# A change to a kernel

A Trainium2 kernel in raw Bass. Each change is traced through the code before it is run; then its result is given, and at the end why.

## The inputs

From the reference program:

~~~python
kernel_name = 'mk_sandwich_d1_jaxref_r8_4d51bd'
~~~

The reference program's inputs, by name, type and shape:

~~~text
L0_attn_x: float32 [4, 512, 128]
L0_attn_Wq: float32 [128, 128]
L0_attn_Wk: float32 [128, 128]
L0_attn_Wv: float32 [128, 128]
L0_attn_Wo: float32 [128, 128]
L0_ffn_w_ln1: float32 [128]
L0_ffn_Wq: float32 [128, 1024]
L0_ffn_Wkva: float32 [128, 48]
L0_ffn_Wkvb: float32 [16, 512]
L0_ffn_Wo: float32 [1024, 128]
L0_ffn_w_ln2: float32 [128]
L0_ffn_Wgate: float32 [128, 8]
L0_ffn_expert_bias: float32 [8]
L0_ffn_Wg: float32 [8, 128, 64]
L0_ffn_Wu: float32 [8, 128, 64]
L0_ffn_Wd: float32 [8, 64, 128]
L0_ffn_sWg: float32 [1, 128, 64]
L0_ffn_sWu: float32 [1, 128, 64]
L0_ffn_sWd: float32 [1, 64, 128]
~~~

## The kernel

This version passes the check below. Parts that the changes do not touch are left out, as marked.

~~~python
from contextlib import ExitStack
import concourse.bass as bass
from concourse import mybir
F32 = mybir.dt.float32
F32R = mybir.dt.float32r
BF16 = mybir.dt.bfloat16
ALU = mybir.AluOpType
ACT = mybir.ActivationFunctionType
AX = mybir.AxisListType
P = 128
B, T, C = 4, 512, 128
NT = T // P
H = 16
G, HG = 4, 4
D1 = C // H
NOPE, ROPE, LAT = 32, 32, 16
D2 = NOPE + ROPE
DK2 = LAT + ROPE
# ... lines 19 to 24 stand in the diff
UNITS = 10
# ... lines 26 to 30 left out
def first_group(layer, b):
# ... lines 32 to 41 stand in the diff
                 ("combT", 0), ("pairB", 0), ("pairA", 1), ("pairB", 1), ("pairA", 2), ("pairB", 2), ("pairA", 3),
# ... lines 43 to 61 stand in the diff
                ((8, 2), "ropeB", 3), ((8, 3), "load2", 0), ((9, 0), "load2", 1), ((9, 1), "load2", 2),
                ((9, 2), "load2", 3))
# ... lines 64 to 76 stand in the diff
                ((17, 3), "ropeA", 3), ((18, 0), "ropeB", 3), ((21, 0), "load2", 0), ((22, 0), "load2", 1),
                ((23, 0), "load2", 2), ((24, 0), "load2", 3))
    plan += row(0, ((20, 0), "experts_in", 0))
    plan += row(0, ((18, 1), "o2T", 0), ((18, 2), "o2y", 0), ((18, 3), "rms2", 0), ((20, 1), "x3T", 0), ((20, 2), "logit", 0),
# ... lines 81 to 87 stand in the diff
                ((24, 2), "ropeA", 3), ((24, 3), "ropeB", 3), ((25, 0), "load2", 0), ((26, 0), "load2", 1),
# ... lines 89 to 92 left out
    return sorted(plan, key=lambda e: (e[0], e[1]))
# ... lines 94 to 101 stand in the diff
BANK0, NORM0, JOB0, TILE0, TURN_OF = {}, {}, {}, {}, []
_n = [0, 0, 0, 0]
for _, _, _stage, _b, _part in BESIDE:
    BANK0[_stage, _b, _part], NORM0[_stage, _b], JOB0[_stage, _b, _part], TILE0[_stage, _b] = _n
# ... lines 106 to 109 left out
for _, _, _stage, _b, _part in BESIDE:
# ... lines 111 to 113 left out
for _, _, _stage, _b, _ in BESIDE:
# ... lines 115 to 117 left out
def block_program(nc, x, wqkv, wo1, wkva, wq_nope, wq_rope, wkvb, wo2, ln1w, ln2w, wgate, gbias, wgu, wgu_s, wd,
                  wd_s, ident, masks, rope1, ropek, ropeq, rank, expert_rows, out):
    with ExitStack() as ctx:
        def sb(name, shape, dt=F32):
            return ctx.enter_context(nc.sbuf_tensor(name, shape, dt))
        def sem(name):
            return ctx.enter_context(nc.semaphore(name))
        wqkv_sb = sb("wqkv_sb", [P, 5, C])
# ... lines 126 to 134 left out
        ident_sb = sb("ident_sb", [P, P])
        identb = sb("identb", [P, P], BF16)
        maskb = sb("maskb", [P, 2, P], BF16)
        rope1_sb = sb("rope1_sb", [P, 2, T])
        ropek_sb = sb("ropek_sb", [P, 2, T])
        ropeq_sb = sb("ropeq_sb", [P, 2, T])
        rank_sb = sb("rank_sb", [P, NT, E])
        erow = sb("erow", [P, 4, P], F32R)
        half = sb("half", [P, NT])
# ... lines 144 to 154 stand in the diff
        vc = sb("vc", [P, NT, C])
        QS1 = sb("QS1", [P, H, T], BF16)
        KS1 = sb("KS1", [P, H, T], BF16)
        V1 = sb("V1", [P, NT, H, 32])
        QC = sb("QC", [P, 2, 2, T], F32R)
        QS2 = sb("QS2", [P, H, T], F32R)
        K1 = sb("K1", [P, 2, T], F32R)
        K2 = sb("K2", [P, 2, T], F32R)
        V2 = sb("V2", [P, 2, NT, 32])
# ... lines 164 to 174 left out
        mx = sb("mx", [P, NT])
        CT = sb("CT", [P, T], F32R)[:]
# ... lines 177 to 180 left out
        masks_sb = pc_flat[:, 0:2 * P].rearrange("p (a b) -> p a b", a=2)
# ... lines 182 to 185 left out
        HH = q_flat[:, 0:5 * T].rearrange("p (n t) -> p n t", t=T)
# ... lines 187 to 189 left out
        y_c = k_flat[:, 0:T].rearrange("p (t c) -> p t c", t=NT)
# ... lines 191 to 196 left out
        lg, probs, eq, key, s1, s2, comb = (gates[:, k] for k in range(7))
        room1 = sb("room1", [P, 4 * T])
        qp = room1[:, 0:3 * T // 2].bitcast(BF16).rearrange("p (a t) -> p a t", a=3)
        kp = room1[:, 3 * T // 2:3 * T].bitcast(BF16).rearrange("p (a t) -> p a t", a=3)
        xT1 = room1[:, 3 * T:4 * T]
        ON2 = room1[:, 0:2 * T].rearrange("p (t c) -> p t c", t=NT)
        hres = [sb("hres0", [P, NT, C])[:], room1[:, 3 * T:4 * T].rearrange("p (t c) -> p t c", t=NT),
                room1[:, 2 * T:3 * T].rearrange("p (t c) -> p t c", t=NT),
                k_flat[:, T:2 * T].rearrange("p (t c) -> p t c", t=NT)]
        scr_q = nc.dram_tensor("scr_q", [B, 3, P, T], BF16, kind="Internal")
        scr_k = nc.dram_tensor("scr_k", [B, 5, P, T], BF16, kind="Internal")
# ... lines 208 to 217 stand in the diff
        st_ready, exp_done = sem("st_ready"), sem("exp_done")
# ... lines 219 to 226 stand in the diff
        high1, middle1, rest1, low1 = sem("high1"), sem("middle1"), sem("rest1"), sem("low1")
        stored1 = sem("stored1")
        stack1_in = [sem(f"stack1_in{g}") for g in range(G)]
        vc_ready, v1_ready, v2_ready = sem("vc_ready"), sem("v1_ready"), sem("v2_ready")
        k_high, k_low = sem("k_high"), sem("k_low")
        ont_ready, y_ready = sem("ont_ready"), sem("y_ready")
        q_high, q_low = sem("q_high"), sem("q_low")
        q_stored = [sem("q_stored0"), sem("q_stored1")]
        stack2_in = [sem(f"stack2_in{g}") for g in range(G)]
        gate_in, gate_exp, comb_ready, ct_high, ct_low = (sem("gate_in"), sem("gate_exp"), sem("comb_ready"),
# ... lines 237 to 249 stand in the diff
                    if n >= -2:
# ... lines 251 to 255 left out
        @block.sync
# ... lines 257 to 265 stand in the diff
                g = m % G
                sp.wait_ge(m_copied, m + 1)
# ... lines 268 to 270 left out
                else:
                    sp.dma_start(QS2[MROW:MROW + 2, HG * g:HG * g + HG, :].bitcast(F32),
                                 MP[0:2 * HG, m % 2, :]).then_inc(m_stacked[g], 16)
            def ln1(b, _):
                if b == 0:
# ... lines 276 to 289 stand in the diff
                for a in range(3):
                    sp.dma_start(QS1[24 * a:24 * a + 24, heads, :],
                                 scr_q[b].rearrange("a (d h) t -> (a d) h t", h=H)[:, heads, :]).then_inc(stack1_in[g], 16)
# ... lines 293 to 296 left out
                def _(b, part):
                    c = QTILE[stage, b, part]
                    sp.wait_ge(q_low, c + 1)
                    tile = part if stage == "qabs" else 2 + part
                    sp.dma_start(scr_2[b, tile].rearrange("a p t -> p a t"), QC[:, c % 2, :, :].bitcast(F32))\
                      .then_inc(q_stored[c % 2], 16)
                return _
            def load2(b, g):
                tiles = [QTILE["qabs", b, 0], QTILE["qabs", b, 1], QTILE["ropeB", b, g]]
# ... lines 306 to 312 stand in the diff
                for a in range(2):
# ... lines 314 to 323 left out
            def fin(b, _):
                sp.wait_ge(out_ready, b + 1)
                sp.dma_start(out_seq[b], xs[b][:]).then_inc(out_sent, 16)
# ... lines 327 to 330 left out
        def _(pe):
# ... lines 332 to 392 left out
                mm.then_inc(o_turned, 1)
# ... lines 394 to 399 stand in the diff
                        pe.wait_ge(stack2_in[m % G], 96 * (SEQ[m] + 1))
# ... lines 401 to 414 left out
            def turnmax(n, _):
# ... lines 416 to 424 left out
                mm.then_inc(bank_full, 1)
# ... lines 426 to 431 stand in the diff
                        mm = pe.transpose(dst[:, P * t:P * t + P], xn[:, t, :], ident_sb[:])
                    mm.then_inc(bank_full, 1)
                return _
# ... lines 435 to 440 stand in the diff
            def k1(b, _):
# ... lines 442 to 470 left out
                def _(b, part):
                    pe.wait_ge(ont_ready, ready(b))
                    dst = bank(BANK0[stage, b, 0])
                    for t in range(NT):
                        for a, w in enumerate(weights):
                            mm = pe.matmul(dst[:, P * t:P * t + P], ONT[:, a, P * t:P * t + P], w, start=(a == 0),
                                           stop=(a == len(weights) - 1))
                    mm.then_inc(bank_full, 1)
# ... lines 479 to 526 left out
            def y3(b, _):
                pe.wait_ge(h_ready, 5 * (b + 1))
                dst = bank(BANK0["y3", b, 0])
                for t in range(NT):
                    pe.matmul(dst[:, P * t:P * t + P], HH[0:I, 4, P * t:P * t + P], wds_sb, start=True, stop=False)
                    for k in range(4):
# ... lines 533 to 540 stand in the diff
                qabs=qabs, ropeA=ropeA, o2T=o2T,
# ... lines 542 to 544 left out
        def _(act):
            def main(n, hh):
                if 0 <= n < NG:
                    h = HG * (n % G) + hh
                    u = n * UNITS + 5 * (hh // 2) + 2 * (hh % 2)
                    scale = (D1 if LAYER[n] == 1 else D2) ** -0.5
# ... lines 551 to 557 stand in the diff
                           .then_inc(exp_done, 1)
# ... lines 559 to 567 left out
            def full(u):
                act.wait_ge(bank_full, u + 1)
                return ps[:, SIDE + u % 2, :]
# ... lines 571 to 580 left out
                act.sem_inc(bank_read[BANK0["turnmax", m, 0] % 2], 1)
            def take(stage, dst, ready, scale=1.0):
                def _(b, part):
                    src = full(BANK0[stage, b, part])
                    act.activation(dst, src, ACT.Copy, scale=scale).then_inc(ready, 1)
                    act.wait_ge(ready, b + 1)
                    act.sem_inc(bank_read[BANK0[stage, b, part] % 2], 1)
                return _
            def parts1(b, _):
                for k, (stage, parts) in enumerate((("q1", qp), ("k1", kp))):
# ... lines 591 to 598 stand in the diff
                    act.activation(parts[:, 1, :], terms[:, j % 2, 0, :], ACT.Copy).then_inc(middle1, 1)
# ... lines 600 to 605 left out
                act.sem_inc(bank_read[BANK0["v1", b, 0] % 2], 1)
            def turned(stage):
                def _(b, part):
                    for a in range(TAKES[stage][0]):
                        u = BANK0[stage, b, 0] + a
                        src = full(u)
                        act.activation(ONT[:, a, :], src, ACT.Copy).then_inc(ont_ready, 1)
                        act.wait_ge(ont_ready, ONT_AFTER[stage, b] - TAKES[stage][0] + a + 1)
                        act.sem_inc(bank_read[u % 2], 1)
                return _
            def kst2(b, _):
                j = JOB0["kst", b, 0]
                act.wait_ge(whole_ready, j + 1)
# ... lines 619 to 632 stand in the diff
                act.sem_inc(bank_read[BANK0["latv", b, 0] % 2], 1)
# ... lines 634 to 641 left out
            def ropeB(b, part):
# ... lines 643 to 645 left out
                act.activation(QC[:, c % 2, 0, :], whole[:, j % 2, :], ACT.Copy).then_inc(q_high, 1)
# ... lines 647 to 652 stand in the diff
            def tanh(stage):
                def _(b, part):
                    k = 5 * b + (0 if stage == "shared" else part + 1)
                    rows = I if stage == "shared" else P
                    src = full(BANK0[stage, b, part])
                    if k >= 2:
# ... lines 659 to 678 stand in the diff
                    pool.wait_ge(terms_ready, j + 1)
                    pool.tensor_tensor(whole[:, j % 2, :], terms[:, j % 2, 0, :], terms[:, j % 2, 1, :], ALU.add)\
                        .then_inc(whole_ready, 1)
                return _
            def parts1(b, _):
                for k, (stage, parts) in enumerate((("q1", qp), ("k1", kp))):
# ... lines 685 to 690 stand in the diff
                    pool.tensor_tensor(parts[:, 2, :], terms[:, j, 0, :], parts[:, 1, :], ALU.subtract).then_inc(low1, 1)
                    pool.wait_ge(low1, 2 * b + k + 1)
# ... lines 693 to 698 left out
            def ropeB(b, part):
# ... lines 700 to 703 left out
                pool.tensor_tensor(QC[:, c % 2, 1, :], whole[:, j, :], QC[:, c % 2, 0, :].bitcast(F32), ALU.subtract)\
# ... lines 705 to 720 stand in the diff
            def step(ins):
                steps[0] += 1
                ins.then_inc(dve_step, 1)
# ... lines 724 to 745 stand in the diff
            def reduce_fill(n, k, src, dst):
# ... lines 747 to 776 left out
            def divide(n):
# ... lines 778 to 780 left out
                if n % G == 0 and SEQ[n]:
# ... lines 782 to 788 stand in the diff
                   .then_inc(on_ready, 1)
            def main(n, hh):
                if hh == 0 and 2 <= n <= NG + 1:
                    divide(n - 2)
                if n + 2 < NG:
                    maxima(n + 2, hh)
# ... lines 795 to 811 stand in the diff
                    if j >= 2:
# ... lines 813 to 818 stand in the diff
                    dve.sem_inc(terms_ready, 1)
                return _
# ... lines 821 to 828 left out
            def wturn(b, _):
                u = BANK0["wturn", 0, 0]
# ... lines 831 to 860 stand in the diff
                dve.tensor_tensor(K2[0:2 * DK2, b % 2, :], whole[0:2 * DK2, j % 2, :],
                                  K1[0:2 * DK2, b % 2, :].bitcast(F32), ALU.subtract).then_inc(k_low, 1)
# ... lines 863 to 873 left out
            def o2y(b, _):
                u = BANK0["o2y", b, 0]
                dve.tensor_tensor(hres[b], hres[b], full(u).rearrange("p (t c) -> p t c", t=NT), ALU.add)\
# ... lines 877 to 889 stand in the diff
                u = BANK0["logit", b, 0]
                dve.tensor_tensor(lg, full(u)[:, 0:NT * E].rearrange("p (t e) -> p t e", t=NT),
                                  gbias_sb[:].unsqueeze(1).to_broadcast([P, NT, E]), ALU.add).then_inc(bank_read[u % 2], 1)
# ... lines 893 to 914 stand in the diff
                dve.tensor_tensor(CT[32:32 + E, :], full(u)[0:E, :], CT[0:E, :].bitcast(F32), ALU.subtract)\
# ... lines 916 to 918 left out
            def gate(stage):
                def _(b, part):
                    u = BANK0[stage, b, part]
                    k = 5 * b + (0 if stage == "shared" else part + 1)
                    rows, row = (I, 4) if stage == "shared" else (P, part)
                    dve.wait_ge(tanh_ready, k + 1)
                    dve.scalar_tensor_tensor(out=gs[0:rows, :], in0=sg[0:rows, k % 2, :], scalar=1.0,
                                             in1=full(u)[0:rows, :], op0=ALU.add, op1=ALU.mult).then_inc(gated, 1)
                    dve.wait_ge(gated, k + 1)
                    dve.sem_inc(bank_read[u % 2], 1)
                    last = dve.scalar_tensor_tensor(out=HH[0:rows, row, :], in0=gs[0:rows, :], scalar=0.5,
                                                    in1=full(u + 1)[0:rows, :], op0=ALU.mult, op1=ALU.mult)
                    last.then_inc(bank_read[(u + 1) % 2], 1)
                    if stage == "shared":
                        dve.wait_ge(bank_read[(u + 1) % 2], (u + 1) // 2 + 1)
                        dve.sem_inc(h_ready, 1)
                return _
            def pairB(b, part):
# ... lines 937 to 939 left out
                dve.tensor_tensor(HH[:, part, :], HH[:, part, :], full(u), ALU.mult).then_inc(h_ready, 1)
                dve.wait_ge(h_ready, 5 * b + part + 2)
# ... lines 942 to 972 stand in the diff
    masks = np.stack([k_above_q, k_above_q.T], axis=1)
# ... lines 974 to 980 left out
    rope1 = np.stack([cos1[d % half1], np.where(d < half1, -1, 1)[:, None].astype(np.float32) * sin1[d % half1]], axis=1)
    rope1 = np.repeat(rope1, H, axis=0)
# ... lines 983 to 994 left out
    return dict(ident=ident, masks=masks, rope1=rope1, ropek=ropek, ropeq=ropeq, rank=rank, expert_rows=rows)
# ... lines 996 to 1000 left out
    wqkv = np.stack([wq[plain1].T, wq[turned1].T, wk[plain1].T, wk[turned1].T, a["L0_attn_Wv"].T], axis=1)
    kva = a["L0_ffn_Wkva"]
    zeros = np.zeros((C, P - 2 * DK2), kva.dtype)
    turned = np.arange(ROPE) ^ 1
# ... lines 1005 to 1030 left out
~~~

## The check

Each version is built for the chip and then run in the instruction-level simulator with its race detector on. The run must end, and the outputs must be finite and agree with the reference within bounds. A version can fail by a data race, a semaphore race, a deadlock, NaN or inf, wrong values, a read of memory that it has not written, or a refusal by the build. The simulator fills memory that was never written with NaN and refuses most reads of bytes that still belong to an earlier tile.

## Change 1, to the kernel above

~~~diff
--- before.py
+++ after.py
@@ -19,6 +19,7 @@
 E, I = 8, 64
 EPS = 1e-5
 MROW = 96
+TWO_ONES = 1.0 + 0x3F80 / 2.0 ** 23
 NEG = -1e30
 FILLS = 11
 VALUES_AT = ((0, 1), (1, 0), (1, 2), (2, 0))
@@ -32,10 +33,15 @@
     return G * PHASES.index((layer, b))
 def beside():
     def prep1(b, at):
-        names = (("ln1", 0), ("ln1n", 0), ("x1T", 0), ("q1", 0), ("k1", 0), ("parts1", 0), ("store1", 0))
-        return [(*slot, name, b, part) for slot, (name, part) in zip(at, names)]
+        names = ("ln1", "ln1n", "x1T", "q1", "k1", "parts1", "parts1b", "store1")
+        return [(*slot, name, b, 0) for slot, name in zip((*at, at[-1]), names)]
     def row(b, *stages):
-        return [(n, h, name, b, part) for (n, h), name, part in stages]
+        out = []
+        for (n, h), name, part in stages:
+            out.append((n, h, name, b, part))
+            if name in ("o1y", "lna", "route"):
+                out.append((*divmod(HG * n + h + 1, HG), name + "2", b, part))
+        return out
     def experts(b, n, tight):
         k = 4 * n
         order = [("o2T", 0), ("o2y", 0), ("rms2", 0), ("x3T", 0), ("logit", 0), ("shared", 0), ("pairA", 0), ("route", 0),
@@ -43,19 +49,21 @@
                  ("pairB", 3), ("y3", 0), ("fin", 0)]
         slots = ((1, 2, 3, 4, 5, 5, 6, 6, 7, 8, 8, 9, 9, 10, 10, 11, 12, 13) if tight else
                  (1, 2, 3, 4, 5, 6, 7, 7, 8, 9, 10, 11, 12, 13, 14, 15, 16, 17))
-        return [((k + s) // 4, (k + s) % 4, name, b, part) for s, (name, part) in zip(slots, order)]
+        return row(b, *((divmod(k + s, HG), name, part) for s, (name, part) in zip(slots, order)))
     plan = [(n - 1, 1, "turnmax", n, 0) for n in range(NG)]
     pre = -3
-    plan += [(pre, 0, name, 0, 0) for name in ("ln1", "ln1n", "x1T", "q1", "k1", "parts1", "v1", "v1c", "store1")]
+    plan += [(pre, 0, name, 0, 0) for name in ("ln1", "ln1n", "consts", "x1T", "q1", "k1", "parts1", "parts1b", "v1",
+                                                 "v1c", "store1")]
     plan += [(pre, 0, "load1", 0, g) for g in range(G)]
     plan += prep1(1, ((-2, 0), (-2, 1), (-2, 2), (-2, 3), (-1, 0), (-1, 2), (-1, 3)))
     plan += row(1, ((-1, 1), "v1", 0), ((4, 2), "v1c", 0))
     plan += [(1 + g, 0, "load1", 1, g) for g in range(G)]
     plan += row(0, ((0, 2), "wprod", 0), ((0, 3), "wturn", 0))
+    plan += [(part // HG, part % HG, "clear2", 0, part) for part in range(G + 1)]
     plan += prep1(2, ((1, 1), (1, 2), (1, 3), (2, 1), (2, 2), (2, 3), (3, 1)))
     plan += row(2, ((4, 3), "v1", 0), ((8, 2), "v1c", 0))
     plan += [(5 + g, 0, "load1", 2, g) for g in range(G)]
-    plan += row(0, ((5, 1), "o1T", 0), ((5, 2), "o1y", 0), ((5, 3), "lna", 0), ((6, 0), "lnb", 0), ((6, 1), "rms", 0),
+    plan += row(0, ((5, 0), "o1T", 0), ((5, 1), "o1y", 0), ((5, 2), "lna", 0), ((6, 0), "lnb", 0),
                 ((6, 2), "x2T", 0), ((6, 3), "kst", 0), ((7, 0), "latv", 0), ((7, 0), "qabs", 0), ((7, 1), "qabs", 1),
                 ((7, 1), "kst2", 0), ((7, 2), "ropeA", 0), ((7, 3), "ropeB", 0), ((7, 3), "ropeA", 1),
                 ((8, 0), "ropeB", 1), ((8, 0), "ropeA", 2), ((8, 1), "ropeB", 2), ((8, 1), "ropeA", 3),
@@ -64,13 +72,13 @@
     plan += prep1(3, ((8, 3), (9, 0), (9, 1), (9, 2), (9, 3), (10, 1), (10, 2)))
     plan += row(3, ((10, 0), "v1", 0), ((12, 2), "v1c", 0))
     plan += [(12, g, "load1", 3, g) for g in range(G)]
-    plan += row(1, ((9, 2), "o1T", 0), ((10, 3), "o1y", 0), ((11, 0), "lna", 0), ((11, 1), "lnb", 0), ((11, 2), "rms", 0),
+    plan += row(1, ((9, 2), "o1T", 0), ((10, 0), "o1y", 0), ((10, 2), "lna", 0), ((11, 0), "lnb", 0),
                 ((11, 3), "x2T", 0), ((12, 0), "kst", 0), ((12, 1), "latv", 0), ((12, 1), "qabs", 0),
                 ((12, 3), "qabs", 1), ((12, 3), "kst2", 0), ((13, 0), "ropeA", 0), ((13, 1), "ropeB", 0),
                 ((13, 1), "ropeA", 1), ((13, 2), "ropeB", 1), ((13, 2), "ropeA", 2), ((13, 3), "ropeB", 2),
                 ((13, 3), "ropeA", 3), ((14, 0), "ropeB", 3), ((16, 3), "load2", 0), ((17, 0), "load2", 1),
                 ((17, 1), "load2", 2), ((17, 2), "load2", 3))
-    plan += row(2, ((14, 1), "o1T", 0), ((14, 2), "o1y", 0), ((14, 3), "lna", 0), ((15, 0), "lnb", 0), ((15, 1), "rms", 0),
+    plan += row(2, ((13, 2), "o1T", 0), ((13, 3), "o1y", 0), ((14, 0), "lna", 0), ((14, 2), "lnb", 0),
                 ((15, 2), "x2T", 0), ((15, 3), "qabs", 0), ((16, 0), "qabs", 1), ((16, 1), "kst", 0),
                 ((16, 2), "latv", 0), ((16, 2), "kst2", 0), ((17, 0), "ropeA", 0), ((17, 1), "ropeB", 0),
                 ((17, 1), "ropeA", 1), ((17, 2), "ropeB", 1), ((17, 2), "ropeA", 2), ((17, 3), "ropeB", 2),
@@ -81,7 +89,7 @@
                 ((20, 3), "shared", 0), ((21, 0), "pairA", 0), ((21, 0), "route", 0), ((21, 1), "combT", 0),
                 ((21, 2), "pairB", 0), ((22, 2), "pairA", 1), ((22, 3), "pairB", 1), ((23, 1), "pairA", 2),
                 ((23, 2), "pairB", 2), ((23, 3), "pairA", 3), ((24, 0), "pairB", 3), ((24, 3), "y3", 0), ((25, 0), "fin", 0))
-    plan += row(3, ((21, 1), "o1T", 0), ((21, 2), "o1y", 0), ((21, 3), "lna", 0), ((22, 0), "lnb", 0), ((22, 1), "rms", 0),
+    plan += row(3, ((21, 0), "o1T", 0), ((21, 1), "o1y", 0), ((21, 2), "lna", 0), ((22, 0), "lnb", 0),
                 ((22, 2), "x2T", 0), ((22, 3), "qabs", 0), ((23, 0), "qabs", 1), ((23, 1), "ropeA", 0),
                 ((23, 2), "ropeB", 0), ((23, 2), "ropeA", 1), ((23, 3), "ropeB", 1), ((23, 3), "ropeA", 2),
                 ((24, 0), "ropeB", 2), ((24, 1), "kst", 0), ((24, 2), "latv", 0), ((24, 2), "kst2", 0),
@@ -94,8 +102,8 @@
 BESIDE = beside()
 LAST = max(e[0] for e in BESIDE)
 TAKES = {"turnmax": (1, 0, 0, 0), "x1T": (1, 0, 0, 0), "q1": (2, 0, 1, 0), "k1": (2, 0, 1, 0), "v1": (1, 0, 0, 0), "wprod": (2, 0, 0, 0),
-         "wturn": (1, 0, 0, 0), "ln1": (0, 1, 0, 0), "ln1n": (0, 0, 0, 1), "o1T": (1, 0, 0, 0), "o1y": (1, 1, 0, 0),
-         "lna": (0, 1, 0, 0), "lnb": (0, 1, 0, 0), "rms": (0, 0, 0, 1), "x2T": (1, 0, 0, 0), "kst": (2, 0, 1, 0),
+         "wturn": (1, 0, 0, 0), "ln1": (0, 1, 0, 0), "ln1n": (0, 0, 0, 1), "o1T": (1, 0, 0, 0), "o1y": (1, 0, 0, 0), "o1y2": (0, 1, 0, 0),
+         "lna2": (0, 1, 0, 0), "lnb": (0, 0, 0, 1), "x2T": (1, 0, 0, 0), "kst": (2, 0, 1, 0),
          "latv": (1, 0, 0, 0), "qabs": (1, 0, 0, 0), "ropeA": (2, 0, 1, 0), "o2T": (2, 0, 0, 0), "o2y": (1, 1, 0, 0),
          "rms2": (0, 0, 0, 1), "x3T": (1, 0, 0, 0), "logit": (1, 0, 0, 0), "combT": (1, 0, 0, 0), "shared": (2, 0, 0, 0),
          "pairA": (2, 0, 0, 0), "pairB": (1, 0, 0, 0), "y3": (1, 1, 0, 0)}
@@ -144,11 +152,12 @@
         xs = [sb(f"x{b}", [P, NT, C]) for b in range(B)]
         xn = sb("xn", [P, NT, C])
         y_b = sb("y_b", [P, NT, C])
-        stats = [sb(f"stats{k}", [P, NT, 6]) for k in range(3)]
-        mv = [sb(f"mv{k}", [P, NT, 2]) for k in range(3)]
-        ve = [sb(f"ve{k}", [P, NT]) for k in range(3)]
-        sq = [sb(f"sq{k}", [P, NT]) for k in range(3)]
-        rstd = [sb(f"rstd{k}", [P, NT]) for k in range(3)]
+        stats = sb("stats", [P, NT, 6])
+        mv = [sb(f"mv{k}", [P, NT, 2]) for k in range(4)]
+        ve = [sb(f"ve{k}", [P, NT]) for k in range(4)]
+        rstd = [sb(f"rstd{k}", [P, NT]) for k in range(4)]
+        sq = sb("sq", [P, NT])
+        sums = sb("sums", [P, NT])
         xT2 = sb("xT2", [P, T])
         terms = sb("terms", [P, 2, 2, T])
         whole = sb("whole", [P, 2, T])
@@ -208,10 +217,11 @@
         scr_2 = nc.dram_tensor("scr_2", [B, 6, 2, P, T], F32, kind="Internal")
         ps = ctx.enter_context(nc.psum_tensor("ps", [P, 8, T], F32))
         ST0, BK_O, SIDE = 2, 5, 6
-        loaded_first, loaded, x_loaded = sem("loaded_first"), sem("loaded"), sem("x_loaded")
+        loaded_first, loaded_qkv, loaded, x_loaded = sem("loaded_first"), sem("loaded_qkv"), sem("loaded"), sem("x_loaded")
+        x0_loaded = sem("x0_loaded")
         loaded_late = sem("loaded_late")
         consts_ready, cleared = sem("consts_ready"), sem("cleared")
-        dve_step = sem("dve_step")
+        dve_step, pool_step = sem("dve_step"), sem("pool_step")
         score_fill, fill_read = sem("score_fill"), sem("fill_read")
         m_step, m_copied = sem("m_step"), sem("m_copied")
         m_stacked = [sem(f"m_stacked{g}") for g in range(G)]
@@ -219,8 +229,7 @@
         pv, ot_ready, o_turned, on_ready = sem("pv"), sem("ot_ready"), sem("o_turned"), sem("on_ready")
         bank_full = sem("bank_full")
         bank_read = [sem("bank_read0"), sem("bank_read1")]
-        var_ready, rstd_ready = sem("var_ready"), sem("rstd_ready")
-        xn_ready = sem("xn_ready")
+        var_ready, xn_ready, x1_ready = sem("var_ready"), sem("xn_ready"), sem("x1_ready")
         xT1_ready, xT2_ready, xT3_ready = sem("xT1_ready"), sem("xT2_ready"), sem("xT3_ready")
         terms_ready, whole_ready = sem("terms_ready"), sem("whole_ready")
         job_done = [sem("job_done0"), sem("job_done1")]
@@ -237,13 +246,17 @@
                                                           sem("ct_high"), sem("ct_low"))
         tanh_ready, gated, h_ready = sem("tanh_ready"), sem("gated"), sem("h_ready")
         out_ready, out_sent = sem("out_ready"), sem("out_sent")
-        FIRST_LOADS = ((ident_sb[:], ident[:]), (wqkv_sb[:], wqkv[:]), (rope1_sb[:], rope1[:]), (masks_sb, masks[:]))
+        FIRST_LOADS = ((ident_sb[:], ident[:]), (masks_sb, masks[:]))
+        QKV_LOADS = ((wqkv_sb[:], wqkv[:]), (rope1_sb[:], rope1[:]))
         LOADS = ((wqn_sb, wq_nope[:]), (wo2_sb, wo2[:]), (wkvb_sb, wkvb[:]), (erow_sb, expert_rows[:]),
                  (wo1_sb[:], wo1[:]), (ln1w_sb[:], ln1w[:]), (wkva_sb[:], wkva[:]), (wqr_sb[:], wq_rope[:]),
                  (ropek_sb[:], ropek[:]), (ropeq_sb[:], ropeq[:]), (ln2w_sb[:], ln2w[:]),
                  (wgate_sb[:], wgate[:]), (gbias_sb[:], gbias[:]), (rank_sb[:], rank[:]))
         LATE_LOADS = ((wgu_sb, wgu[:]), (wgus_sb, wgu_s[:]), (wd_sb, wd[:]), (wds_sb, wd_s[:]))
-        ALL_FIRST, ALL_LOADED = 16 * len(FIRST_LOADS), 16 * len(LOADS)
+        STORED1 = 16 * 8
+        ALL_FIRST, ALL_QKV, ALL_LOADED = 16 * len(FIRST_LOADS), 16 * len(QKV_LOADS), 16 * len(LOADS)
+        STACK_ZEROS, CONSTS, EROW, WCO = 1, 2, 3, 4
+        HALF, QUERY_ZEROS, V1_ONES, LAYER2 = 1, 2, 3, 3 + G + 5
         def stream(engine_main, stages):
             for n in range(-3, LAST + 1):
                 for hh in range(HG):
@@ -257,9 +270,11 @@
         def _(sp):
             x_seq = x.rearrange("(b n p) c -> b p n c", b=B, p=P)
             out_seq = out.rearrange("(b n p) c -> b p n c", b=B, p=P)
-            sp.dma_start(xs[0][:], x_seq[0]).then_inc(x_loaded, 16)
+            sp.dma_start(xs[0][:], x_seq[0]).then_inc(x0_loaded, 16)
             for dst, src in FIRST_LOADS:
                 sp.dma_start(dst, src).then_inc(loaded_first, 16)
+            for dst, src in QKV_LOADS:
+                sp.dma_start(dst, src).then_inc(loaded_qkv, 16)
             for dst, src in LOADS:
                 sp.dma_start(dst, src).then_inc(loaded, 16)
             def turnmax(m, _):
@@ -276,14 +291,17 @@
                     for k in range(1, B):
                         sp.dma_start(xs[k][:], x_seq[k]).then_inc(x_loaded, 16)
             def store1(b, _):
-                sp.wait_ge(low1, 2 * (b + 1))
-                sp.dma_start(scr_q[b].rearrange("a p t -> p a t"), qp).then_inc(stored1, 16)
-                sp.dma_start(scr_k[b, 0:3].rearrange("a p t -> p a t"), kp).then_inc(stored1, 16)
-                sp.dma_start(scr_k[b, 3:5].rearrange("a p t -> p a t"), kp[:, 0:2, :]).then_inc(stored1, 16)
+                for a, ready in enumerate((high1, middle1, low1)):
+                    sp.wait_ge(ready, 2 * (b + 1))
+                    sp.dma_start(scr_q[b, a], qp[:, a, :]).then_inc(stored1, 16)
+                    sp.dma_start(scr_k[b, a], kp[:, a, :]).then_inc(stored1, 16)
+                    if a < 2:
+                        sp.dma_start(scr_k[b, 3 + a], kp[:, a, :]).then_inc(stored1, 16)
             def load1(b, g):
-                sp.wait_ge(stored1, 48 * (b + 1))
+                sp.wait_ge(stored1, STORED1 * (b + 1))
                 if b == 0:
-                    sp.wait_ge(consts_ready, 3)
+                    sp.wait_ge(consts_ready, CONSTS)
+                    sp.wait_ge(cleared, QUERY_ZEROS)
                 else:
                     sp.wait_ge(st_ready, UNITS * (first_group(1, b - 1) + g + 1))
                 heads = slice(HG * g, HG * g + HG)
@@ -306,7 +324,7 @@
                 for k in range(2):
                     sp.wait_ge(q_stored[k], 16 * max([c // 2 + 1 for c in tiles if c % 2 == k] + [1]))
                 if b == 0:
-                    sp.wait_ge(cleared, 1)
+                    sp.wait_ge(cleared, LAYER2)
                 else:
                     sp.wait_ge(st_ready, UNITS * (first_group(2, b - 1) + g + 1))
                 heads = slice(HG * g, HG * g + HG)
@@ -394,6 +412,8 @@
             def main(n, hh):
                 if hh == 0 and n + 2 < NG:
                     m = n + 2
+                    if m == 0:
+                        pe.wait_ge(consts_ready, CONSTS)
                     if LAYER[m] == 1:
                         pe.wait_ge(stack1_in[m % G], 96 * (SEQ[m] + 1))
                     else:
@@ -426,6 +446,8 @@
             def turn_tile(stage):
                 def _(b, part):
                     u = BANK0[stage, b, part]
+                    if u == 0:
+                        pe.wait_ge(loaded_first, ALL_FIRST)
                     pe.wait_ge(xn_ready, TURN_OF.index(u) + 1)
                     dst = bank(u)
                     for t in range(NT):
@@ -435,6 +457,8 @@
             def project(u, w, xT, rows=P):
                 pe.matmul(bank(u)[0:rows, :], w, xT, start=True, stop=True).then_inc(bank_full, 1)
             def q1(b, _):
+                if b == 0:
+                    pe.wait_ge(loaded_qkv, ALL_QKV)
                 pe.wait_ge(xT1_ready, b + 1)
                 for k in range(2):
                     project(BANK0["q1", b, 0] + k, wqkv_sb[:, k, :], xT1)
@@ -533,8 +557,6 @@
                         mm = pe.matmul(dst[:, P * t:P * t + P], HH[:, k, P * t:P * t + P], wd_sb[:, k, :], start=False,
                                        stop=(k == 3))
                 mm.then_inc(bank_full, 1)
-            pe.wait_ge(loaded_first, ALL_FIRST)
-            pe.wait_ge(consts_ready, 3)
             stream(main, dict(
                 turnmax=turnmax, x1T=turn_tile("x1T"), q1=q1, k1=k1, v1=v1, wprod=wprod, wturn=wturn, o1T=o1T,
                 o1y=outputs("o1y", lambda b: ONT_AFTER["o1T", b], [wo1_sb[:]]), x2T=turn_tile("x2T"), kst=kst, latv=latv,
@@ -551,7 +573,7 @@
                     if hh == 0 and n >= 2:
                         act.wait_ge(pv, n - 1)
                     if n <= 1 and hh == 0:
-                        act.wait_ge(consts_ready, 5 if n else 1)
+                        act.wait_ge(consts_ready, WCO if n else CONSTS)
                     for k in range(2):
                         act.wait_ge(st_ready, u + k + 1)
                         act.activation(PA[:, h % 8, T * k:T * k + T], ps[:, ST0 + (u + k) % 3, :], ACT.Exp, scale=scale)\
@@ -591,8 +613,9 @@
                     j = JOB0[stage, b, 0]
                     act.wait_ge(whole_ready, j + 1)
                     if b and k == 0:
-                        act.wait_ge(stored1, 48 * b)
+                        act.wait_ge(stored1, STORED1 * b)
                     act.activation(parts[:, 0, :], whole[:, j % 2, :], ACT.Copy).then_inc(high1, 1)
+            def parts1b(b, _):
                 for k, (stage, parts) in enumerate((("q1", qp), ("k1", kp))):
                     j = JOB0[stage, b, 0]
                     act.wait_ge(rest1, 2 * b + k + 1)
@@ -619,14 +642,14 @@
                 if b >= 2:
                     act.wait_ge(st_ready, UNITS * (first_group(2, b - 2) + G))
                 if b == 0:
-                    act.wait_ge(consts_ready, 3)
+                    act.wait_ge(cleared, LAYER2)
                 act.activation(K1[0:2 * DK2, b % 2, :], whole[0:2 * DK2, j % 2, :], ACT.Copy).then_inc(k_high, 1)
             def latv(b, _):
                 src = full(BANK0["latv", b, 0])
                 if b >= 2:
                     act.wait_ge(pv, first_group(2, b - 2) + G)
                 if b == 0:
-                    act.wait_ge(cleared, 2)
+                    act.wait_ge(cleared, LAYER2)
                 act.activation(V2[:, b % 2, :, 0:LAT], src[:, 0:NT * LAT].rearrange("p (t r) -> p t r", t=NT), ACT.Copy)\
                    .then_inc(v2_ready, 1)
                 act.wait_ge(v2_ready, b + 1)
@@ -647,6 +670,14 @@
             def logit(b, _):
                 act.wait_ge(gate_in, b + 1)
                 act.activation(probs, key, ACT.Exp).then_inc(gate_exp, 1)
+            def o1y(b, _):
+                u = BANK0["o1y", b, 0]
+                src = full(u)
+                if b:
+                    act.wait_ge(x1_ready, b)
+                act.activation(y_b[:].rearrange("p t c -> p (t c)"), src, ACT.Copy).then_inc(y_ready, 1)
+                act.wait_ge(y_ready, b + 1)
+                act.sem_inc(bank_read[u % 2], 1)
             def combT(b, _):
                 src = full(BANK0["combT", b, 0])
                 act.activation(CT[0:E, :], src[0:E, :], ACT.Copy).then_inc(ct_high, 1)
@@ -659,20 +690,77 @@
                         act.wait_ge(gated, k - 1)
                     act.activation(sg[0:rows, k % 2, :], src[0:rows, :], ACT.Tanh, scale=0.5).then_inc(tanh_ready, 1)
                 return _
-            act.wait_ge(loaded_first, ALL_FIRST)
             stream(main, dict(
-                turnmax=turnmax, x1T=take("x1T", xT1, xT1_ready), v1=v1, parts1=parts1, o1T=turned("o1T"),
+                turnmax=turnmax, x1T=take("x1T", xT1, xT1_ready), v1=v1, parts1=parts1, parts1b=parts1b,
+                o1T=turned("o1T"), o1y=o1y,
                 x2T=take("x2T", xT2[:], xT2_ready, ln1w_sb[:]), kst2=kst2, latv=latv, qabs=qabs, ropeB=ropeB,
                 o2T=turned("o2T"), x3T=take("x3T", xT3, xT3_ready, ln2w_sb[:]), logit=logit, combT=combT,
                 shared=tanh("shared"), pairA=tanh("pairA")))
         @block.gpsimd
         def _(pool):
-            def power(stage, chain):
-                def _(b, part):
-                    k = NORM0[stage, b]
-                    pool.wait_ge(var_ready, k + 1)
-                    pool.tensor_tensor(rstd[chain][:], ve[chain][:], half[:], ALU.pow).then_inc(rstd_ready, 1)
-                return _
+            steps = [0]
+            def step(ins):
+                steps[0] += 1
+                ins.then_inc(pool_step, 1)
+                pool.wait_ge(pool_step, steps[0])
+            def power(chain):
+                step(pool.tensor_tensor(rstd[chain][:], ve[chain][:], half[:], ALU.pow))
+            def deviation(stage, b, chain):
+                pool.wait_ge(var_ready, NORM0[stage, b] + 1)
+                power(chain)
+            def normalise(dst, src, chain):
+                for t in range(NT):
+                    last = pool.tensor_scalar(dst[:, t, :], src[:, t, :], mv[chain][:, t, 0:1], rstd[chain][:, t:t + 1],
+                                              ALU.subtract, ALU.mult)
+                return last
+            def rescale(dst, src, chain):
+                for t in range(NT):
+                    last = pool.tensor_scalar(dst[:, t, :], src[:, t, :], rstd[chain][:, t:t + 1], None, ALU.mult)
+                return last
+            def tile_free(stage, b):
+                j = TILE0[stage, b]
+                if j:
+                    pool.wait_ge(bank_full, TURN_OF[j - 1] + 1)
+            def ln1n(b, _):
+                deviation("ln1", b, 0)
+                tile_free("ln1n", b)
+                normalise(xn, xs[b], 0).then_inc(xn_ready, 1)
+            def lna(b, _):
+                deviation("o1y2", b, 1)
+                step(normalise(y_b, y_b, 1))
+                pool.tensor_tensor(xs[b][:], xs[b][:], y_b[:], ALU.add).then_inc(x1_ready, 1)
+            def lnb(b, _):
+                deviation("lna2", b, 1)
+                if b == 2:
+                    pool.wait_ge(stored1, STORED1 * B)
+                normalise(hres[b], xs[b], 1)
+                step(pool.tensor_tensor(sq[:], mv[1][:, :, 1], rstd[1][:], ALU.mult))
+                step(pool.tensor_tensor(sq[:], sq[:], rstd[1][:], ALU.mult))
+                step(pool.tensor_scalar(ve[1][:], sq[:], EPS, None, ALU.add))
+                power(1)
+                tile_free("lnb", b)
+                rescale(xn, hres[b], 1).then_inc(xn_ready, 1)
+            def rms2(b, _):
+                deviation("o2y", b, 2)
+                tile_free("rms2", b)
+                rescale(xn, hres[b], 2).then_inc(xn_ready, 1)
+            def fin(b, _):
+                deviation("y3", b, 3)
+                step(normalise(y_c, y_c, 3))
+                pool.tensor_tensor(xs[b][:], xs[b][:], y_c, ALU.add).then_inc(out_ready, 1)
+            def clear(ins, count):
+                ins.then_inc(cleared, 1)
+                pool.wait_ge(cleared, count)
+            def clear2(_, part):
+                if part < G:
+                    clear(pool.memset(QS2[64:P, HG * part:HG * part + HG].bitcast(F32), 0.0), V1_ONES + 1 + part)
+                else:
+                    n = V1_ONES + G
+                    clear(pool.memset(V2[:], 1.0), n + 1)
+                    clear(pool.memset(K1[:].bitcast(F32), 0.0), n + 2)
+                    clear(pool.memset(K2[:].bitcast(F32), 0.0), n + 3)
+                    clear(pool.memset(CT.bitcast(F32), 0.0), n + 4)
+                    clear(pool.memset(K1[MROW:P].bitcast(F32), 1.0), n + 5)
             def add_terms(stage):
                 def _(b, part):
                     j = JOB0[stage, b, part]
@@ -685,6 +773,7 @@
                     j = JOB0[stage, b, 0] % 2
                     pool.wait_ge(high1, 2 * b + k + 1)
                     pool.tensor_tensor(terms[:, j, 0, :], whole[:, j, :], parts[:, 0, :], ALU.subtract).then_inc(rest1, 1)
+            def parts1b(b, _):
                 for k, (stage, parts) in enumerate((("q1", qp), ("k1", kp))):
                     j = JOB0[stage, b, 0] % 2
                     pool.wait_ge(middle1, 2 * b + k + 1)
@@ -705,16 +794,12 @@
                     .then_inc(q_low, 1)
                 pool.wait_ge(q_low, c + 1)
                 pool.sem_inc(job_done[j], 1)
-            pool.memset(V1[:], 1.0)
-            pool.memset(V2[:], 1.0)
-            pool.memset(half[:], -0.5).then_inc(cleared, 1)
-            pool.wait_ge(cleared, 1)
-            pool.memset(QS2[64:P].bitcast(F32), 0.0).then_inc(cleared, 1)
-            pool.wait_ge(cleared, 2)
+            clear(pool.memset(half[:], -0.5), HALF)
+            clear(pool.memset(QS1[64:P].bitcast(F32), 0.0), QUERY_ZEROS)
+            clear(pool.memset(V1[:], 1.0), V1_ONES)
             stream(lambda n, hh: None, dict(
-                ln1=power("ln1", 0), q1=add_terms("q1"), k1=add_terms("k1"), parts1=parts1, v1c=v1c,
-                o1y=power("o1y", 1), lna=power("lna", 1), lnb=power("lnb", 1), kst=add_terms("kst"),
-                ropeA=add_terms("ropeA"), ropeB=ropeB, o2y=power("o2y", 2), y3=power("y3", 2)))
+                clear2=clear2, ln1n=ln1n, q1=add_terms("q1"), k1=add_terms("k1"), parts1=parts1, parts1b=parts1b, v1c=v1c,
+                lna=lna, lnb=lnb, kst=add_terms("kst"), ropeA=add_terms("ropeA"), ropeB=ropeB, rms2=rms2, fin=fin))
         @block.vector
         def _(dve):
             steps = [0]
@@ -724,22 +809,13 @@
                 dve.wait_ge(dve_step, steps[0])
             def moments(src, chain):
                 for t in range(NT):
-                    last = dve.bn_stats(stats[chain][:, t, :], src[:, t, :])
+                    last = dve.bn_stats(stats[:, t, :], src[:, t, :])
                 step(last)
                 for t in range(NT):
-                    last = dve.bn_aggr(mv[chain][:, t, :], stats[chain][:, t, :])
+                    last = dve.bn_aggr(mv[chain][:, t, :], stats[:, t, :])
                 step(last)
             def layer_var(chain):
                 dve.tensor_scalar(ve[chain][:], mv[chain][:, :, 1], EPS, None, ALU.add).then_inc(var_ready, 1)
-            def normalise(dst, src, chain):
-                for t in range(NT):
-                    last = dve.tensor_scalar(dst[:, t, :], src[:, t, :], mv[chain][:, t, 0:1], rstd[chain][:, t:t + 1],
-                                             ALU.subtract, ALU.mult)
-                return last
-            def rescale(dst, src, chain):
-                for t in range(NT):
-                    last = dve.tensor_scalar(dst[:, t, :], src[:, t, :], rstd[chain][:, t:t + 1], None, ALU.mult)
-                return last
             def full(u):
                 dve.wait_ge(bank_full, u + 1)
                 return ps[:, SIDE + u % 2, :]
@@ -782,7 +858,7 @@
                     stage = "o1T" if LAYER[n] == 1 else "o2T"
                     dve.wait_ge(bank_full, BANK0[stage, SEQ[n] - 1, 0] + TAKES[stage][0])
                 if n == first_group(2, 0):
-                    dve.wait_ge(stored1, 48 * B)
+                    dve.wait_ge(stored1, STORED1 * B)
                 step(dve.reciprocal(rec[:], bank[:, :, :, w]))
                 dve.tensor_tensor(on[:].rearrange("p t (h d) -> p t h d", h=H)[:, :, HG * (n % G):HG * (n % G) + HG, :],
                                   bank[:, :, :, 0:w], rec[:].unsqueeze(3).to_broadcast([P, NT, HG, w]), ALU.mult)\
@@ -795,17 +871,18 @@
                     if hh == 3:
                         split_max(n + 2)
             def ln1(b, _):
-                dve.wait_ge(x_loaded, 16 if b == 0 else 16 * B)
+                if b == 0:
+                    dve.wait_ge(x0_loaded, 16)
+                else:
+                    dve.wait_ge(x_loaded, 16 * (B - 1))
                 moments(xs[b], 0)
                 layer_var(0)
-            def tile_free(stage, b):
-                j = TILE0[stage, b]
-                if j:
-                    dve.wait_ge(bank_full, TURN_OF[j - 1] + 1)
-            def ln1n(b, _):
-                dve.wait_ge(rstd_ready, NORM0["ln1", b] + 1)
-                tile_free("ln1n", b)
-                normalise(xn, xs[b], 0).then_inc(xn_ready, 1)
+            def consts(b, _):
+                dve.wait_ge(loaded_first, ALL_FIRST)
+                dve.tensor_copy(identb[:], ident_sb[:])
+                dve.tensor_copy(maskb[:], masks_sb)
+                dve.wait_ge(consts_ready, STACK_ZEROS)
+                dve.memset(KS1[MROW:P].bitcast(F32), TWO_ONES).then_inc(consts_ready, 1)
             def rotation(stage, table):
                 def _(b, part):
                     u, j = BANK0[stage, b, part], JOB0[stage, b, part]
@@ -813,6 +890,8 @@
                         dve.wait_ge(job_done[j % 2], j // 2)
                     for k in range(2):
                         src = full(u + k)
+                        if u == BANK0["q1", 0, 0] and k == 0:
+                            dve.wait_ge(loaded_qkv, ALL_QKV)
                         last = dve.tensor_tensor(terms[:, j % 2, k, :], src, table[:, k, :], ALU.mult)
                         last.then_inc(bank_read[(u + k) % 2], 1)
                     dve.wait_ge(bank_read[(u + 1) % 2], (u + 1) // 2 + 1)
@@ -831,30 +910,14 @@
                 dve.tensor_copy(wco_sb[:].rearrange("p a b -> p (a b)"), full(u)[:, 0:2 * P]).then_inc(bank_read[u % 2], 1)
                 dve.wait_ge(bank_read[u % 2], u // 2 + 1)
                 dve.sem_inc(consts_ready, 1)
-            def o1y(b, _):
-                u = BANK0["o1y", b, 0]
-                dve.tensor_copy(y_b[:].rearrange("p t c -> p (t c)"), full(u)).then_inc(bank_read[u % 2], 1)
-                dve.wait_ge(bank_read[u % 2], u // 2 + 1)
+            def o1y2(b, _):
+                dve.wait_ge(y_ready, b + 1)
                 moments(y_b, 1)
                 layer_var(1)
-            def lna(b, _):
-                dve.wait_ge(rstd_ready, NORM0["o1y", b] + 1)
-                step(normalise(y_b, y_b, 1))
-                step(dve.tensor_tensor(xs[b][:], xs[b][:], y_b[:], ALU.add))
+            def lna2(b, _):
+                dve.wait_ge(x1_ready, b + 1)
                 moments(xs[b], 1)
                 layer_var(1)
-            def lnb(b, _):
-                dve.wait_ge(rstd_ready, NORM0["lna", b] + 1)
-                if b == 2:
-                    dve.wait_ge(stored1, 48 * B)
-                normalise(hres[b], xs[b], 1)
-                step(dve.tensor_tensor(sq[1][:], mv[1][:, :, 1], rstd[1][:], ALU.mult))
-                step(dve.tensor_tensor(sq[1][:], sq[1][:], rstd[1][:], ALU.mult))
-                dve.tensor_scalar(ve[1][:], sq[1][:], EPS, None, ALU.add).then_inc(var_ready, 1)
-            def rms(b, _):
-                dve.wait_ge(rstd_ready, NORM0["lnb", b] + 1)
-                tile_free("rms", b)
-                rescale(xn, hres[b], 1).then_inc(xn_ready, 1)
             def kst2(b, _):
                 j = JOB0["kst", b, 0]
                 dve.wait_ge(k_high, b + 1)
@@ -877,13 +940,9 @@
                    .then_inc(bank_read[u % 2], 1)
                 dve.wait_ge(bank_read[u % 2], u // 2 + 1)
                 moments(hres[b], 2)
-                step(dve.tensor_tensor(sq[2][:], mv[2][:, :, 0], mv[2][:, :, 0], ALU.mult))
-                dve.scalar_tensor_tensor(out=ve[2][:], in0=sq[2][:], scalar=EPS, in1=mv[2][:, :, 1], op0=ALU.add,
+                step(dve.tensor_tensor(sums[:], mv[2][:, :, 0], mv[2][:, :, 0], ALU.mult))
+                dve.scalar_tensor_tensor(out=ve[2][:], in0=sums[:], scalar=EPS, in1=mv[2][:, :, 1], op0=ALU.add,
                                          op1=ALU.add).then_inc(var_ready, 1)
-            def rms2(b, _):
-                dve.wait_ge(rstd_ready, NORM0["o2y", b] + 1)
-                tile_free("rms2", b)
-                rescale(xn, hres[b], 2).then_inc(xn_ready, 1)
             def wide(v):
                 return v[:].unsqueeze(2).to_broadcast([P, NT, E])
             def logit(b, _):
@@ -893,22 +952,23 @@
                 dve.wait_ge(bank_read[u % 2], u // 2 + 1)
                 step(dve.tensor_reduce(mx[:], lg, AX.X, ALU.max))
                 dve.tensor_tensor(key, lg, wide(mx), ALU.subtract).then_inc(gate_in, 1)
+            def choose(prob, chosen):
+                step(dve.tensor_reduce(mx[:], prob, AX.X, ALU.max))
+                step(dve.tensor_tensor(eq, prob, wide(mx), ALU.is_ge))
+                step(dve.tensor_tensor(key, eq, rank_sb[:], ALU.mult))
+                step(dve.tensor_reduce(mx[:], key, AX.X, ALU.max))
+                step(dve.tensor_tensor(chosen, key, wide(mx), ALU.is_equal))
             def route(b, _):
                 dve.wait_ge(gate_exp, b + 1)
-                for prob, chosen in ((probs, s1), (lg, s2)):
-                    step(dve.tensor_reduce(mx[:], prob, AX.X, ALU.max))
-                    step(dve.tensor_tensor(eq, prob, wide(mx), ALU.is_ge))
-                    step(dve.tensor_tensor(key, eq, rank_sb[:], ALU.mult))
-                    step(dve.tensor_reduce(mx[:], key, AX.X, ALU.max))
-                    step(dve.tensor_tensor(chosen[:], key, wide(mx), ALU.is_equal))
-                    if chosen is s1:
-                        step(dve.scalar_tensor_tensor(out=lg, in0=s1, scalar=-2.0, in1=probs, op0=ALU.mult,
-                                                      op1=ALU.add))
+                choose(probs, s1)
+                step(dve.scalar_tensor_tensor(out=lg, in0=s1, scalar=-2.0, in1=probs, op0=ALU.mult, op1=ALU.add))
+            def route2(b, _):
+                choose(lg, s2)
                 step(dve.tensor_tensor(s1, s1, s2, ALU.add))
                 step(dve.tensor_tensor(s2, probs, s1, ALU.mult))
                 step(dve.tensor_reduce(mx[:], s2, AX.X, ALU.add))
-                step(dve.reciprocal(sq[2][:], mx[:]))
-                dve.tensor_tensor(comb, s2, wide(sq[2]), ALU.mult).then_inc(comb_ready, 1)
+                step(dve.reciprocal(sums[:], mx[:]))
+                dve.tensor_tensor(comb, s2, wide(sums), ALU.mult).then_inc(comb_ready, 1)
             def combT(b, _):
                 u = BANK0["combT", b, 0]
                 dve.wait_ge(ct_high, b + 1)
@@ -942,31 +1002,19 @@
                 dve.sem_inc(bank_read[u % 2], 1)
             def y3(b, _):
                 u = BANK0["y3", b, 0]
+                if b:
+                    dve.wait_ge(out_ready, b)
                 dve.tensor_tensor(y_c, hres[b], full(u).rearrange("p (t c) -> p t c", t=NT), ALU.add)\
                    .then_inc(bank_read[u % 2], 1)
                 dve.wait_ge(bank_read[u % 2], u // 2 + 1)
-                moments(y_c, 2)
-                layer_var(2)
-            def fin(b, _):
-                dve.wait_ge(rstd_ready, NORM0["y3", b] + 1)
-                step(normalise(y_c, y_c, 2))
-                dve.tensor_tensor(xs[b][:], xs[b][:], y_c, ALU.add).then_inc(out_ready, 1)
-            dve.wait_ge(loaded_first, ALL_FIRST)
-            dve.tensor_copy(identb[:], ident_sb[:])
-            dve.tensor_copy(maskb[:], masks_sb)
-            dve.memset(QS1[64:P].bitcast(F32), 0.0)
-            dve.memset(KS1[64:P].bitcast(F32), 0.0)
-            dve.memset(K1[:].bitcast(F32), 0.0)
-            dve.memset(K2[:].bitcast(F32), 0.0)
-            dve.memset(CT.bitcast(F32), 0.0).then_inc(consts_ready, 1)
-            dve.wait_ge(consts_ready, 1)
-            dve.memset(KS1[MROW:P], 1.0).then_inc(consts_ready, 1)
-            dve.memset(K1[MROW:P].bitcast(F32), 1.0).then_inc(consts_ready, 1)
+                moments(y_c, 3)
+                layer_var(3)
+            dve.memset(KS1[64:P].bitcast(F32), 0.0).then_inc(consts_ready, 1)
             stream(main, dict(
-                ln1=ln1, ln1n=ln1n, q1=rotation("q1", rope1_sb), k1=rotation("k1", rope1_sb), wprod=wprod, wturn=wturn,
-                o1y=o1y, lna=lna, lnb=lnb, rms=rms, kst=rotation("kst", ropek_sb), kst2=kst2, qabs=qabs,
-                ropeA=rotation("ropeA", ropeq_sb), o2y=o2y, rms2=rms2, logit=logit, route=route, combT=combT,
-                shared=gate("shared"), pairA=gate("pairA"), pairB=pairB, y3=y3, fin=fin))
+                ln1=ln1, consts=consts, q1=rotation("q1", rope1_sb), k1=rotation("k1", rope1_sb), wprod=wprod, wturn=wturn,
+                o1y2=o1y2, lna2=lna2, kst=rotation("kst", ropek_sb), kst2=kst2, qabs=qabs,
+                ropeA=rotation("ropeA", ropeq_sb), o2y=o2y, logit=logit, route=route, route2=route2, combT=combT,
+                shared=gate("shared"), pairA=gate("pairA"), pairB=pairB, y3=y3))
 def _constants(np):
     ident = np.eye(P, dtype=np.float32)
     k_above_q = np.triu(np.full((P, P), NEG, np.float32), 1)
~~~

### Trace

1. Hunks in order.
- Constants: `TWO_ONES` is added.
- Plan: `prep1` gains `parts1b`. `row` adds `o1y2`, `lna2` and `route2` one slot later. `experts` goes through `row`. `rms` goes, `consts` and `clear2` arrive, and several o1T/o1y/lna/lnb slots move.
- `TAKES`: norms now sit on `o1y2` and `lna2`, and the tile on `lnb`.
- Buffers: one `stats`, four `mv`/`ve`/`rstd`, single `sq` and `sums`.
- Semaphores: `loaded_qkv`, `x0_loaded`, `pool_step` and `x1_ready` are added, `rstd_ready` is removed, and `STORED1` is 128.
- SP: first loads split, store1 per part, new waits in load1 and load2.
- PE: start waits move into `main`, `turn_tile` and `q1`.
- Act: `parts1b`, `o1y`, cleared waits, start wait removed.
- Pool: `normalise`, `rescale`, ln1n, lna, lnb, rms2, fin and the memsets.
- DVE: `consts`, `o1y2`, `lna2`, split `route`, `y3` wait, shortened start.

2. Is the packed ones value right? 0x3F80/2^23 added to 1.0 gives bits 0x3F803F80, exact in fp32, so each bf16 half is 0x3F80 = 1.0. `KS1[MROW:P].bitcast(F32)` covers rows 96..127.

3. `consts_ready`: DVE's zero memset of KS1 gives 1. `consts` waits for 1, and its ones memset gives 2 = `CONSTS`. The copies of `identb` and `maskb` precede that memset on the in-order DVE queue. PE waits for `CONSTS` at m = 0, before the first score and before turnmax at (-1,1). Act waits for it before group 0 writes `PA`. The old count of 5 lost one increment (K1 ones), so `WCO` = 4 fits. The increment that makes 3 is in lines left out. Whether an omitted line waits for a literal 4 or 5 cannot be read.

4. `cleared`: half 1, QS1 zeros 2, V1 3. `clear2` parts 0..3 give 4..7. Part 4 has n = 7 and gives 8, 9, 10, 11, 12. `LAYER2` = 3+4+5 = 12, which agrees.
The slots are (0,0)..(1,0). The first layer-2 users are Act `latv` (7,0), Act `kst2` (7,1) and SP `load2` (8,2), all waiting for 12. SP's first QS2 stacking of maxima comes later in SP's order. CT is first written by Act `combT`, after Act has waited for 12. K1's ones follow its zeros through `pool.wait_ge(cleared, count)`. Nothing printed reads these buffers earlier.

5. QS1 zeros now come from Pool. Could `load1` overwrite rows 64..71 before the memset? `sp.wait_ge(cleared, QUERY_ZEROS)` precedes its DMAs, and PE reaches QS1 through `stack1_in`. Closed.

6. Stores: parts 0, 1, 2 issue 3+3+2 = 8 DMAs, 128 increments. `load1` waits for 128(b+1), and Act `parts1` waits for 128b before rewriting qp. Batch b's DMAs follow `high1 >= 2(b+1)`, which follows that Act wait, so no increment of a later batch can fill an earlier wait. The loads of x[1..3] make 48 = 16*(B-1). x[0] has its own semaphore.

7. Removed start waits. Who reads `ident_sb` first? DVE's `consts` and PE at u = 0, each after `loaded_first`. `wqkv_sb`: q1(0) waits for `loaded_qkv`, and k1 and v1 follow on PE. `rope1_sb`: the first rotation waits for `ALL_QKV` before its first multiply. DVE ln1(0) needs x[0] only.

8. Chain 0. DVE ln1(1) at (-2,0) writes `mv[0]`, which Pool reads in ln1n(0). DVE has already passed q1(0)'s `bank_full`, which stands behind xT1, the x1T transpose and `xn_ready`. The same holds for ln1(2) at (1,1) and ln1(3) at (8,3).

9. Chain 1, b = 0. Act o1y (5,1) copies the bank into `y_b`, then `y_ready` 1. DVE o1y2 (5,2) increments `var_ready`. Pool lna normalises, steps, adds into xs[0], then `x1_ready` 1. DVE lna2 (5,3) waits for it and only then rewrites `mv[1]`. Pool lnb (6,0) waits for the next `var_ready`.
The next writer of `mv[1]`, o1y2(1) at (10,1), follows DVE's kst(0), hence Pool's rescale. Act o1y(1) waits for `x1_ready >= 1` before writing `y_b`. For b = 3, kst(2) (16,1) precedes o1y2(3) (21,2).

10. Inside Pool lnb, `normalise(hres[b], xs[b], 1)` carries no increment. Could `rescale` read stale hres? The Trainium skill's GPSIMD reference says consecutive Pool instructions are no barrier between cores, and each core keeps its own 16 partitions. These operations stay within a partition, and four stepped Pool instructions stand between. `power(1)` reads `ve[1]` after a step. Operands are SBUF only, and Pool touches no PSUM.

11. `hres[1]` is the xT1 region. o1y(1) moved to (10,0), where v1(3) also reads xT1. In the plan `row(3, ((10, 0), "v1", 0)...)` is added before row 1 and the sort is stable, so v1's bank comes first. Act's `full` for o1y(1) therefore covers v1, and y_ready, var_ready and Pool carry that order to lnb at (11,0). `hres[2]` overlaps kp, closed by `pool.wait_ge(stored1, STORED1 * B)`.

12. Tiles: the xn writers ln1n, lnb, rms2 alternate with x1T, x2T, x3T: (6,0)/(6,2), (9,0)/(9,1), (11,0)/(11,3), (14,2)/(15,2), (18,3)/(20,1), (22,0)/(22,2). `tile_free` waits for the previous transposes. Norm counts: each of ln1, o1y2, lna2, o2y, y3 increments `var_ready` once and takes one number.

13. Chains 2 and 3. o2y(b+1) follows DVE's logit(b), hence Pool rms2(b). y3(b) waits for `out_ready >= b`, so `y_c` and `mv[3]` are free. `sums` is used on DVE alone, with steps. `route2` is emitted ahead of combT in the same slot (21,1), and in experts at 7 or 8 likewise. `parts1b` has no rotation between it and `parts1`, and job reuse still waits for `job_done`.

14. Deadlock: does o1T at (5,0) or (21,0) wait for something later? DVE's divide(3) and divide(19) run in DVE main at (5,0) and (21,0), ahead of side stages. PE's turn of the same group is left out. If it sat after hh = 0, PE would block at o1T. DVE needing it already at (n,0) suggests an early place, but no printed line settles it. Of the other new waits, `x1_ready` at (5,3) on (5,2) and `out_ready` on the previous fin point backwards in the plan.

15. Weighing: no printed line yields a fault. The riskiest new access is Pool's write of `hres[1]` over xT1, closed by the stable order v1 then o1y and Act's `full(u)` wait. The remaining doubts are the unseen place of PE's turn and an unseen `consts_ready` literal, and either could hang. The forecast is a pass, with deadlock as the likeliest alternative.

Verdict before the run: it passes the check (chance of passing: 77 in 100).

### Result

The version passed the check.

## Why change 1 passed

A near version failed with a semaphore race:

~~~text
SemaphoreRace: SP (I-71) increments semaphore 103:x_loaded from 16 to 32 and is not ordered after DVE (I-6935)'s wait for it >= 16, which can be met by SP (I-52) (incremented it to 16) and also by this update: on hardware the wait may pass after either.
~~~

From that version to this one:

~~~diff
--- before.py
+++ after.py
@@ -219,4 +219,5 @@
         ST0, BK_O, SIDE = 2, 5, 6
         loaded_first, loaded_qkv, loaded, x_loaded = sem("loaded_first"), sem("loaded_qkv"), sem("loaded"), sem("x_loaded")
+        x0_loaded = sem("x0_loaded")
         loaded_late = sem("loaded_late")
         consts_ready, cleared = sem("consts_ready"), sem("cleared")
@@ -270,5 +271,5 @@
             x_seq = x.rearrange("(b n p) c -> b p n c", b=B, p=P)
             out_seq = out.rearrange("(b n p) c -> b p n c", b=B, p=P)
-            sp.dma_start(xs[0][:], x_seq[0]).then_inc(x_loaded, 16)
+            sp.dma_start(xs[0][:], x_seq[0]).then_inc(x0_loaded, 16)
             for dst, src in FIRST_LOADS:
                 sp.dma_start(dst, src).then_inc(loaded_first, 16)
@@ -871,5 +872,8 @@
                         split_max(n + 2)
             def ln1(b, _):
-                dve.wait_ge(x_loaded, 16 if b == 0 else 16 * B)
+                if b == 0:
+                    dve.wait_ge(x0_loaded, 16)
+                else:
+                    dve.wait_ge(x_loaded, 16 * (B - 1))
                 moments(xs[b], 0)
                 layer_var(0)
~~~

The most fragile place is the first read of `xs[0]` on DVE. SP issues x[0], and at stage `ln1` with b = 0 it issues x[1..3]; no wait of SP's on DVE is printed between them. The near version kept both on `x_loaded`, with DVE waiting for `16 if b == 0 else 16 * B`. The message names SP's update from 16 to 32, unordered after DVE's wait for 16: either could meet it.

Here x[0] increments only `x0_loaded`, so `dve.wait_ge(x0_loaded, 16)` has one source. `x_loaded` receives 3 × 16 = 48, and DVE waits for that total, `16 * (B - 1)`, which no partial set can reach.

The shared semaphore also stood in the passing kernel. There DVE began with `dve.wait_ge(loaded_first, ALL_FIRST)` on loads issued after x[0]; that likely satisfied the detector, and this change removes it from before `ln1`.

The rule comes from the message. The Trainium skill's DMA page agrees for the chip: DMAs in flight on one semaphore can fill each other's count, and completion is not first in, first out per issuing engine.

The trace in hindsight. The forecast was right. Step 6 decided it: x[1..3] "make 48 = 16*(B-1)" and x[0] has its own semaphore. It gave both facts but did not say which race they close, and step 15 ranked `hres[1]` as riskiest instead. Step 4 is false in "SP `load2` (8,2)": the plan has `((8, 3), "load2", 0)`, and (8,2) is ropeB; the wait for 12 still holds. Steps 3 and 14 rested on left-out lines. The pass settles, in the simulator, the unseen `consts_ready` literal and the place of PE's turn before o1T: neither hangs.

To carry over. When a change removes a start-up wait, check every semaphore shared by several DMAs for a wait on less than the full count issued, where a later increment is ordered neither after that wait nor after the increments it counted. Where there is one, give the early load its own semaphore, and wait for the whole total on the rest.
